# A change to a kernel

A Trainium2 kernel in raw Bass. Each change is traced through the code before it is run; then its result is given, and at the end why.

## The kernel

This version passes the check below. Parts that the changes do not touch are left out, as marked.

~~~python
import concourse.bass as bass
from concourse import mybir
F32 = mybir.dt.float32
BF16 = mybir.dt.bfloat16
F32R = mybir.dt.float32r
U32 = mybir.dt.uint32
ALU = mybir.AluOpType
ACT = mybir.ActivationFunctionType
AX = mybir.AxisListType.X
P = 128
C = 256
CT = C // P
NB, T = 4, 256
TOK = NB * T
TT = TOK // P
HALF = 512
NH = TOK // HALF
# ... lines 18 to 23 left out
def half(h):
    return slice(h * HALF, (h + 1) * HALF)
def tile(i, n=P):
    return slice(i * n, (i + 1) * n)
# ... lines 28 to 31 left out
        self.sem, self.n = nc.alloc_semaphore(name), 0
# ... lines 33 to 36 left out
    def __init__(self, sem, base=0):
        self.sem, self.base, self.total = sem, base, base
    def up(self, n=1):
        self.total += n
        return self.sem
    def at(self, n):
        return self.sem, self.base + n
class Kernel:
    def __init__(self, nc, d, out):
# ... lines 46 to 48 left out
        self.v_steps, self.a_steps = Steps(nc, "vector_steps"), Steps(nc, "scalar_steps")
        self.fences = nc.alloc_semaphore("stage_fence")
        self.pairs = [nc.alloc_psum_tensor(f"bank{i}", [P, 2, 512], F32) for i in range(4)]
        self.banks = [self.pairs[i // 2][:, i % 2, :] for i in range(8)]
        b = self.buf
        self.XT, self.XC = b("residual", [P, CT, TOK]), b("conditioned", [P, CT, TOK])
        self.ident, self.identb = b("ident", [P, P]), b("identb", [P, P], BF16)
# ... lines 56 to 83 left out
    def at(self, base):
        self.base = base
# ... lines 86 to 97 left out
    def vcol(self, name, n=0):
        at = self.d["vec_offsets"][name] + n
        return self.vecs[:, at:at + 1]
# ... lines 101 to 110 left out
def mm(e, out, pairs, start=True, stop=True):
    last = None
    for n, (lhs, rhs) in enumerate(pairs):
        last = e.matmul(out, lhs, rhs, start=start and n == 0, stop=stop and n == len(pairs) - 1, skip_group_check=True)
    return last
# ... lines 116 to 119 left out
    for at, (l, ct) in enumerate(jobs):
# ... lines 121 to 166 left out
    l, ct = job
# ... lines 168 to 172 left out
    for l, ct in jobs:
# ... lines 174 to 214 left out
    for ct in range(CT):
        last = e.scalar_tensor_tensor(dst[:, ct, half(h)], src[:, ct, half(h)], k.vcol(wname, ct), rs[:, half(h)], ALU.mult, ALU.mult)
# ... lines 217 to 257 left out
    h, ct = q // 2, q % 2
# ... lines 259 to 262 left out
    h, ct = q // 2, q % 2
# ... lines 264 to 274 left out
    h, ct = q // 2, q % 2
# ... lines 276 to 285 left out
    h, ct = q // 2, q % 2
# ... lines 287 to 347 left out
        e.activation(db, db, ACT.Exp, scale=-1.0).then_inc(k["first_inverse"].up(), 1)
# ... lines 349 to 357 left out
    e.activation(wv, wv, ACT.Exp, scale=-1.0).then_inc(k["decay_exp"].up(), 1)
# ... lines 359 to 370 left out
    ct = q % 2
# ... lines 372 to 377 left out
    ct = q % 2
# ... lines 379 to 439 left out
    m, banks = k.linear, k.banks
# ... lines 441 to 514 left out
    for ct in range(CT):
# ... lines 516 to 523 left out
        last = e.scalar_tensor_tensor(m.o[:, c, half(h)], m.o[:, c, half(h)], m.w12[:, c:c + 1], m.rs[:, half(h)], ALU.mult, ALU.mult)
# ... lines 525 to 562 left out
    m, banks = k.linear, k.banks
# ... lines 564 to 619 left out
def linear_tensor(k, e):
    m, banks = k.linear, k.banks
# ... lines 622 to 640 left out
    for n in range(m.UNITS + 1):
# ... lines 642 to 699 left out
        if n < m.UNITS and n % 2 == 0:
# ... lines 701 to 703 left out
            e.matmul(banks[1][:, P:2 * P], m.kt[s % 2][:, :], m.values(n), start=True, stop=True, skip_group_check=True).then_inc(k["l0_state"].up(), 1)
# ... lines 705 to 707 left out
        last = e.matmul(banks[2][:, :], m.wsq[:, c, :], a[:, :], start=c == 0, stop=c == CT - 1, skip_group_check=True)
    last.then_inc(k["square_sums"].up(), 1)
    e.wait_ge(*k["normed"].at(4))
    for ct in range(CT):
# ... lines 712 to 721 left out
        last = e.transpose(k.banks[6 + tt // 4][0:n, tile(tt % 4)], src[:, tt, :], k.ident[:, :])
# ... lines 723 to 728 left out
        last = k.v_tick()
# ... lines 730 to 793 left out
def top1_sync(k, e):
# ... lines 795 to 799 left out
    e.dma_start(m.sorted.rearrange("(s p) c -> p s c", p=P), m.zero[:, :].unsqueeze(1).to_broadcast([P, m.BLOCKS, C])).then_inc(k["m0_cleared"].up(16), 16)
# ... lines 801 to 807 left out
def top1_places(k, e):
    m, banks, E = k.top1, k.banks, k.top1.E
# ... lines 810 to 830 left out
    e.tensor_tensor(m.begin[:, :], m.ends[:, :], m.tiles[:, :], ALU.subtract).then_inc(st, 1)
# ... lines 832 to 841 left out
    e.tensor_tensor(m.beyond[:, :, :], m.slots().unsqueeze(2).to_broadcast([P, m.BLOCKS, E]),
                    m.ends[:, :].unsqueeze(1).to_broadcast([P, m.BLOCKS, E]), ALU.is_ge).then_inc(st, 1)
# ... lines 844 to 853 left out
def top1_shared_add(k, e, part):
    for c in range(CT):
        for h in range(NH):
            o = k.XT[:, c, half(h)]
            e.wait_ge(*k["m0_shared_down"].at(4 * part + 4))
            e.tensor_tensor(o, o, k.banks[c * NH + h][:, :], ALU.add).then_inc(k["m0_shared_added"].up(), 1)
def top1_vector(k, e):
    m, banks = k.top1, k.banks
# ... lines 862 to 898 left out
def top1_scalar(k, e):
    m, banks = k.top1, k.banks
# ... lines 901 to 903 left out
    for tt in range(TT):
        e.wait_ge(*k["m0_turned"].at(tt // 2 * 2 + 2))
        e.activation(m.xtok[:, tt, :], banks[1 + tt // 2][:, tt % 2 * C:(tt % 2 + 1) * C], ACT.Copy, scale=m.gate[:, tt:tt + 1]).then_inc(k["m0_x_ready"].up(), 1)
# ... lines 907 to 910 left out
    def x_out(s):
# ... lines 912 to 914 left out
        e.copy(flat(m.xs[s % 2][:, :, :]), banks[0][:, 0:C]).then_inc(k["m0_xs"].up(), 1)
    x_out(0)
    for s in range(m.BLOCKS + 2):
# ... lines 918 to 925 left out
        if o >= 0:
# ... lines 927 to 930 left out
            e.copy(m.o[i][:, :], banks[6 + o % 2][:, 0:C]).then_inc(k["m0_out"].up(), 1)
        o = s - 1
        if 0 <= o < m.BLOCKS:
# ... lines 934 to 936 left out
            e.copy(flat(m.ht[o % 2][:, :, :]), banks[1][:, :]).then_inc(k["m0_ht"].up(), 1)
# ... lines 938 to 953 left out
        at = bass.IndirectOffsetOnAxis(ap=m.row_at[:, s:s + 1], axis=0)
# ... lines 955 to 965 left out
    m, banks, F = k.top1, k.banks, k.top1.F
# ... lines 967 to 974 left out
    for bank, w in ((banks[6], m.before()), (banks[7], k.ones[:, :])):
# ... lines 976 to 1043 left out
class Banded:
# ... lines 1045 to 1050 left out
    def __init__(self, k):
# ... lines 1052 to 1075 left out
        self.rows = k.nc.dram_tensor("b_values", [NB, 3 * self.Q + T, C], F32).ap()
# ... lines 1077 to 1082 left out
def banded_sync(k, e):
# ... lines 1084 to 1091 left out
    e.dma_start(m.rows[:, 0:first, :].rearrange("b r c -> r b c"), m.zero[:, :].unsqueeze(1).to_broadcast([first, NB, C])).then_inc(k["store_b_zero"].up(16), 16)
    e.wait_ge(*k["b_vg_out"].at(1))
    for i in range(2):
        e.dma_start(m.vw[64 * i + 48:64 * i + 64, :, :], m.vg[:, :].unsqueeze(1).to_broadcast([m.NG, TOK // 32, C])).then_inc(k["load_b_vg"].up(16), 16)
# ... lines 1096 to 1121 left out
def banded_vector(k, e):
    m, banks = k.banded, k.banks
# ... lines 1124 to 1128 left out
    for h in range(NH):
        e.wait_ge(*k["b_mean"].at(h + 1))
        mean = m.rs[:, half(h)].unsqueeze(1).to_broadcast([P, CT, HALF])
        e.tensor_tensor(m.xn[:, :, half(h)], k.XC[:, :, half(h)], mean, ALU.subtract).then_inc(k["b_centred"].up(), 1)
# ... lines 1133 to 1136 left out
    for i in range(2):
        e.tensor_copy(m.kw[i][:, :, 3 * m.Q:], banks[3][:, tile(i, m.NG)].unsqueeze(1).to_broadcast([P, m.NW, m.NG])).then_inc(k["b_kg_out"].up(), 1)
# ... lines 1139 to 1141 left out
    for n in range(m.GROUPS + 1):
        if n < m.GROUPS:
# ... lines 1144 to 1150 left out
            e.tensor_tensor(s, scores, wide(0, n), ALU.subtract).then_inc(k["b_shifted"].up(), 1)
# ... lines 1152 to 1167 left out
def banded_keys(k, e, n, bank):
# ... lines 1169 to 1176 left out
    for i in range(3):
        e.copy(kw[:, :, 2 - i:, tile(i, m.Q)], src[:, :, 0:m.W - 2 + i, :]).then_inc(k["b_keys"].up(), 1)
def banded_queries(k, e, n, bank):
# ... lines 1180 to 1183 left out
    e.copy(m.qs[:, :], bank[:, :]).then_inc(k["b_queries"].up(), 1)
def banded_scalar(k, e):
    m, banks = k.banded, k.banks
# ... lines 1187 to 1196 left out
    for tt in range(TT):
        e.wait_ge(*k["b_values"].at(tt + 1))
        e.copy(m.values()[:, tt, :], banks[tt % 3][:, 0:C]).then_inc(k["b_values_out"].up(), 1)
    banded_keys(k, e, 0, banks[5])
    for n in range(m.GROUPS + 2):
        o = n - 2
        if o >= 0:
# ... lines 1204 to 1206 left out
            e.copy(flat(m.pt[o % 2][:, :, :]), banks[2][:, :]).then_inc(k["b_turned_out"].up(), 1)
        if n < m.GROUPS:
            s = m.s[n % m.NS][:, :, :]
            e.wait_ge(*k["b_shifted"].at(n + 1))
            e.activation(s, s, ACT.Exp, scale=0.25).then_inc(k["b_exp"].up(), 1)
# ... lines 1212 to 1214 left out
        if o >= 0:
# ... lines 1216 to 1221 left out
            for i in range(4):
                rows = slice(32 * i, 32 * i + 32)
                dst = m.o4[rows, 2 * hh:2 * hh + 2, h * HALF + g * P:h * HALF + (g + 1) * P].rearrange("p a (w q) -> p w a q", q=m.Q)
                e.copy(dst, mixed[rows, :, 2 * i:2 * i + 2, :]).then_inc(k["b_out"].up(), 1)
# ... lines 1226 to 1229 left out
def banded_pool(k, e):
# ... lines 1231 to 1239 left out
    for h in range(NH):
        conditioned(k, e, 2, h)
        e.tensor_tensor(k.XT[:, :, half(h)], k.XT[:, :, half(h)], k.XC[:, :, half(h)], ALU.add).then_inc(k["b_residual"].up(), 1)
# ... lines 1243 to 1246 left out
def banded_tensor(k, e):
    m, banks = k.banded, k.banks
    for h in range(NH):
        conditioned(k, e, 2, h)
        mm(e, banks[h][:, :], [(k.ones[:, :], k.XC[:, c, half(h)]) for c in range(CT)]).then_inc(k["b_sum"].up(), 1)
# ... lines 1252 to 1356 left out
        after = k.base
# ... lines 1358 to 1385 left out
def lora_vector(k, e):
    m, banks, E = k.lora, k.banks, k.lora.E
# ... lines 1388 to 1397 left out
    e.tensor_tensor(pr, pr, bc(st[:, 0, :]), ALU.subtract).then_inc(k["r_shifted"].up(), 1)
# ... lines 1399 to 1424 left out
    for h in range(NH):
        background = wkv_vector(k, e, [(4 + h, 0), (4 + h, 1)])
        for c in range(CT):
# ... lines 1428 to 1430 left out
            e.tensor_tensor(m.md[c][:, :], m.maskx[:, 1, c, :], m.maskx[:, 0, c, :], ALU.subtract).then_inc(k.v_steps.sem, 1)
# ... lines 1432 to 1469 left out
def lora_scalar(k, e):
    m, banks = k.lora, k.banks
# ... lines 1472 to 1475 left out
    for h in range(NH):
# ... lines 1477 to 1479 left out
        for c in range(CT):
            for i in range(2):
                e.wait_ge(*k["r_spread"].at(6 * h + 2 * c + i + 1))
                e.copy(m.maskx[:, i, c, :], banks[m.SELX[h][c][i]][:, :]).then_inc(k["r_spread_out"].up(), 1)
        for i in range(2):
            e.wait_ge(*k["r_spread"].at(6 * h + 4 + i + 1))
            e.copy(m.rwb[:, i, :], banks[m.SEL[h][i]][:, :]).then_inc(k["r_spread_out"].up(), 1)
# ... lines 1487 to 1499 left out
        at = {u: n for n, u in enumerate(m.order())}
# ... lines 1501 to 1505 left out
def lora_tensor(k, e):
    m, banks, FT = k.lora, k.banks, k.lora.FT
# ... lines 1508 to 1511 left out
    at = {u: n for n, u in enumerate(units)}
    def low_products(h, c):
        for b, w in zip(m.LOW[h][c], (m.a1, m.a3)):
            mm(e, banks[b][:, :], [(w[:, x, tile(c)], k.XC[:, x, half(h)]) for x in range(CT)]).then_inc(k["r_low"].up(), 1)
# ... lines 1516 to 1530 left out
        bank = banks[m.DOWN[h][c]][:, :]
# ... lines 1532 to 1581 left out
    e.wait_ge(*k["residual"].at(7))
# ... lines 1583 to 1678 left out
def grouped_centre(k, e, g):
# ... lines 1680 to 1686 left out
    e.tensor_tensor(heads, heads, m.mean[:, :].unsqueeze(2).to_broadcast([P, CT * (m.R + 1), D]), ALU.subtract).then_inc(k["g_centred"].up(), 1)
# ... lines 1688 to 1695 left out
def grouped_rotate(k, e, f, j):
# ... lines 1697 to 1711 left out
    e.tensor_tensor(o, o, turn[:, :], ALU.subtract if j < 4 else ALU.add).then_inc(k["g_rotated"].up(), 1)
# ... lines 1713 to 1742 left out
def grouped_add(k, e, l, c):
# ... lines 1744 to 1746 left out
    if l >= m.STEPS - 2 and c == CT - 1:
        e.drain().then_inc(k["residual"].up(), 1)
# ... lines 1749 to 1806 left out
def grouped_copy(k, e, f, j):
    m, n = k.grouped, 5 * f + j
    bank = k.banks[(9 * f + j) % 2]
# ... lines 1810 to 1813 left out
    e.activation(m.q[f % 2][:, j, :], bank[:, :], ACT.Copy, scale=k.vcol("g_qn_w" if j else "g_kn_w")).then_inc(k["g_copied"].up(), 1)
def grouped_variance(k, e, f, j):
# ... lines 1816 to 1819 left out
    e.activation(m.rs[:, j, :], k.banks[2][:, :], ACT.Identity, scale=1.0 / m.D, bias=k.eps_col(1e-6)).then_inc(k["g_variance"].up(), 1)
# ... lines 1821 to 1824 left out
def grouped_root(k, e, f, first, last):
    rs = k.grouped.rs[:, first:last, :]
    e.wait_ge(*k["g_logged"].at(f + 1))
    e.activation(rs, rs, ACT.Exp, scale=-0.5).then_inc(k["g_root"].up(), 1)
# ... lines 1829 to 1835 left out
def grouped_normal(k, e, a, u):
# ... lines 1837 to 1839 left out
    for i, cols in enumerate((slice(0, P), slice(P, m.W))):
        e.activation(s[:, cols], s[:, cols], ACT.Copy, scale=m.st[:, 2, c + i:c + i + 1]).then_inc(k["g_normal"].up(), 1)
def grouped_turned_out(k, e, a, b, j):
# ... lines 1843 to 1846 left out
    e.copy(m.pt[n % 2][:, :], k.banks[5][:, :]).then_inc(k["g_turned_out"].up(), 1)
def grouped_tanh(k, e, f, i):
# ... lines 1849 to 1852 left out
    e.activation(m.th[f % 2][:, i, :], k.banks[(9 * f + 5 + i) % 2][:, :], ACT.Tanh, scale=0.5).then_inc(k["g_tanh"].up(), 1)
# ... lines 1854 to 1908 left out
def grouped_project(k, e, f, j):
# ... lines 1910 to 1913 left out
    bank = grouped_free(k, e, f, j)
    mm(e, bank[:, :], [(m.wqk[:, c, hd * D:(hd + 1) * D], k.XC[:, c, half(f % 2)]) for c in range(CT)]).then_inc(k["g_projected"].up(), 1)
def grouped_project_gate(k, e, f, i):
    m, D = k.grouped, k.grouped.D
    e.wait_ge(*k["load_g_gv"].at(16 * (f // 2 + 1)))
    bank = grouped_free(k, e, f, 5 + i)
    mm(e, bank[:, :], [(m.wgv[:, c, i * D:(i + 1) * D], k.XC[:, c, half(f % 2)]) for c in range(CT)]).then_inc(k["g_gate"].up(), 1)
# ... lines 1921 to 1928 left out
        at = (f % 2) * 4 + x
        last = mm(e, k.banks[7][:, tile(x)], [(k.XC[:, c, tile(at)], m.wgv[:, c, m.R * D:(m.R + 1) * D]) for c in range(CT)])
# ... lines 1931 to 1937 left out
def grouped_scores(k, e, a, u):
# ... lines 1939 to 1941 left out
    bank = k.banks[3 + n % 2]
# ... lines 1943 to 1946 left out
    e.matmul(bank[:, P:P + T], q[:, P:T], kk, start=False, stop=True, skip_group_check=True).then_inc(k["g_scores"].up(), 1)
# ... lines 1948 to 1953 left out
        last = e.transpose(k.banks[5][:, tile(hd)], m.pp[4 * b + hd][:, tile(j)], k.ident[:, :])
    last.then_inc(k["g_turned"].up(), 1)
def grouped_mix(k, e, a, b, j):
# ... lines 1957 to 1961 left out
    e.matmul(k.banks[6][:, :], m.v[a % 2][:, tile(2 * b + j // 2)], m.pt[n % 2][:, :], start=j < 2, stop=j != 1, skip_group_check=True).then_inc(k["g_mixed"].up(), 1)
# ... lines 1963 to 2001 left out
class Quantised:
    I = 704
# ... lines 2004 to 2007 left out
    def __init__(self, k):
        b, I, IT, ROWS = k.buf, self.I, self.IT, self.ROWS
# ... lines 2010 to 2014 left out
        self.raw = [b(f"q_raw{i}", [P, 4 * C]) for i in range(2)]
# ... lines 2016 to 2027 left out
def quantised_chunk(k, e, i):
# ... lines 2029 to 2031 left out
    if i < 3:
        e.dma_start(m.raw[i % 2][:, :].rearrange("p (o c) -> p o c", c=C), d["q_rows1"][:, 4 * i:4 * i + 4, :]).then_inc(k[f"load_q_rows{i % 2}"].up(16), 16)
    else:
        e.dma_start(m.raw[i % 2][:, 0:m.I], d["q_rows2"][:, i - 3, :]).then_inc(k[f"load_q_rows{i % 2}"].up(16), 16)
def quantised_greatest(k, e, i):
    m = k.quantised
    raw, ws = m.raw[i % 2], m.ws[:, :, :]
    e.wait_ge(*k[f"load_q_rows{i % 2}"].at(16 * (i // 2 + 1)))
    if i < 3:
        n = min(4, m.OT - 4 * i)
        dst, src = ws[:, 0, 4 * i:4 * i + n], raw[:, 0:n * C].rearrange("p (o c) -> p o c", c=C)
    else:
        dst, src = ws[:, 0, m.OT + i - 3:m.OT + i - 2], raw[:, 0:m.I]
# ... lines 2045 to 2050 left out
def quantised_weights(k, e, i):
# ... lines 2052 to 2055 left out
    else:
        src, dst, inv = m.w2f[:, :, :], m.w2t[:, :, :], m.inv[:, 2 * m.I:m.ROWS * P].unsqueeze(1).to_broadcast([P, m.IT, C])
# ... lines 2058 to 2075 left out
def quantised_vector(k, e):
    m, banks, I = k.quantised, k.banks, k.quantised.I
    e.wait_ge(*k["load_q_scales"].at(16))
    for n in range(TT + 7):
        tt = n - 7
        if 0 <= tt < TT:
# ... lines 2082 to 2086 left out
            if tt % 4 == 3:
                e.drain().then_inc(k["residual"].up(), 1)
# ... lines 2089 to 2114 left out
def quantised_scalar(k, e):
    m, banks, I = k.quantised, k.banks, k.quantised.I
    pb = [banks[5][:, :].bitcast(BF16), banks[6][:, :].bitcast(BF16)]
    for n in range(TT + 6):
        tt = n - 5
        if 0 <= tt < TT:
# ... lines 2121 to 2124 left out
            e.copy(flat(m.hqt[i][:, 0:m.IT - 1, :]), pb[1][:, 0:(m.IT - 1) * P]).then_inc(k["q_ht_out"].up(), 1)
            e.copy(m.hqt[i][0:64, m.IT - 1, :], pb[1][0:64, (m.IT - 1) * P:m.IT * P]).then_inc(k["q_ht_out"].up(), 1)
        tt = n - 2
        if 0 <= tt < TT:
# ... lines 2129 to 2132 left out
            e.copy(flat(m.xqt[i][:, :, :]), pb[0][:, 0:C]).then_inc(k["q_xt_out"].up(), 1)
        tt = n
        if 0 <= tt < TT:
# ... lines 2136 to 2138 left out
            e.copy(m.xt[tt % 2][:, :], banks[4][:, 0:C]).then_inc(k["q_rows_out"].up(), 1)
        tt = n - 4
        if 0 <= tt < TT:
# ... lines 2142 to 2144 left out
            e.activation(m.hb[tt % 2][:, :], m.tmp[tt % 2][:, :], ACT.Identity, bias=k.eps_col(-ROUND)).then_inc(k["q_hidden_bytes"].up(), 1)
# ... lines 2146 to 2153 left out
        if 0 <= tt < TT:
# ... lines 2155 to 2157 left out
            e.activation(m.xb[tt % 2][:, :], m.xt[tt % 2][:, :], ACT.Identity, bias=k.eps_col(-ROUND)).then_inc(k["q_rows_bytes"].up(), 1)
def quantised_tensor(k, e):
    m, banks, I = k.quantised, k.banks, k.quantised.I
    pb = [banks[5][:, :].bitcast(BF16), banks[6][:, :].bitcast(BF16)]
    for n in range(TT + 7):
        tt = n - 6
        if 0 <= tt < TT:
# ... lines 2165 to 2167 left out
            for c in range(CT):
                last = e.transpose(banks[3][:, tile(c)], m.ob[tt % 2][:, tile(c)], k.ident[:, :])
# ... lines 2170 to 2181 left out
        if 0 <= tt < TT:
# ... lines 2183 to 2186 left out
            for c in range(CT):
                last = e.transpose(banks[4][:, tile(c)], k.XC[:, c, tile(tt)], k.ident[:, :])
# ... lines 2189 to 2212 left out
                    e.wait_ge(*k["q_up_out"].at(3 * (tt - 1) + b + 1))
                mm(e, banks[b][:, 0:w], [(m.xqt[tt % 2][:, c, :], m.w1t[:, c, c_:c_ + w]) for c in range(CT)]).then_inc(k["q_up"].up(), 1)
class Selective:
    EI, N, ET = 512, 16, 4
    NP = 8
    NBU = 4
    JOBS = [(h, et, np) for h in range(NH) for et in range(4) for np in range(8)]
    def __init__(self, k):
        b, ET, N, EI = k.buf, self.ET, self.N, self.EI
        k.at(k.low)
        self.win, self.wsk, self.wout = b("s_win", [P, CT, EI]), b("s_wsk", [P, CT, EI]), b("s_wout", [P, ET, C])
        self.wd1, self.wd2, self.wbc = b("s_wd1", [P, ET, P]), b("s_wd2", [P, 1, EI]), b("s_wbc", [P, ET, 2 * N])
        self.an = b("s_an", [P, ET, N])
        self.u, self.dl, self.du, self.sp = [b(n, [P, ET, TOK]) for n in ("s_u", "s_dl", "s_du", "s_sp")]
        self.y, self.sk = self.dl, self.sp
        self.bc3, self.pick3 = b("s_bc3", [6 * N, TOK], BF16), b("s_pick3", [6 * N, 2 * N], BF16)
        self.rs, self.r1 = b("s_rs", [P, TOK]), b("s_r1", [P, TOK])
        self.rest = [b(f"s_rest{i}", [2 * N, HALF]) for i in range(2)]
# ... lines 2231 to 2246 stand in the diff
    for a, name in ((m.wd1, "s_wd1"), (m.wd2, "s_wd2"), (m.an, "s_alog"), (m.wbc, "s_wbc"), (m.wsk, "s_wskip"), (m.wout, "s_wout")):
        e.dma_start(a[:, :, :], d[name]).then_inc(k["load_s"].up(16), 16)
def selective_conv(k, e, h, et):
    m = k.selective
    bank, n = k.banks[4 * h + et][:, :].rearrange("p (b t) -> p b t", b=2), 3 * (4 * h + et)
    uo = m.u[:, et, half(h)].rearrange("p (b t) -> p b t", b=2)
    e.wait_ge(*k["s_in_out"].at(4 * h + et + 1))
    for j in range(1, 4):
# ... lines 2255 to 2280 stand in the diff
    e.wait_ge(*k["s_skip_gate"].at(n + 1))
    e.tensor_tensor(m.y[:, et, half(h)], k.banks[6][:, :], m.sk[:, et, half(h)], ALU.mult).then_inc(k["s_outputs"].up(), 1)
def selective_add(k, e, h, ct):
    o = k.XT[:, ct, half(h)]
    e.wait_ge(*k["s_final"].at(2 * h + ct + 1))
    added = k["residual"] if ct == CT - 1 else k["s_added"]
    e.tensor_tensor(o, o, k.banks[0 if h and ct else 7][:, :], ALU.add).then_inc(added.up(), 1)
def selective_vector(k, e):
    m, banks, N, ET = k.selective, k.banks, k.selective.N, k.selective.ET
# ... lines 2290 to 2302 stand in the diff
    for b in range(4):
        e.memset(banks[b][:, :].rearrange("p (b t) -> p b t", t=T)[:, :, 0:1], 0.0).then_inc(k["s_resets"].up(), 1)
    for et in range(ET):
        if et < 2:
            e.wait_ge(*k["s_log"].at(et + 1))
        o = m.dl[:, et, half(0)]
        e.tensor_tensor(o, o, m.sp[:, et, half(0)], ALU.add).then_inc(k["s_delta"].up(), 1)
# ... lines 2310 to 2315 stand in the diff
        if n < last:
            b = flat(m.bu[n % m.NBU][:, :, :])
            e.wait_ge(*k["s_decay"].at(2 * n + 2))
# ... lines 2319 to 2334 stand in the diff
            e.wait_ge(*k["s_spread_c"].at(n))
# ... lines 2336 to 2351 stand in the diff
    def low_out(h):
        e.wait_ge(*k["s_low"].at(h + 1))
# ... lines 2354 to 2360 stand in the diff
    def softplus_log(h):
# ... lines 2362 to 2367 stand in the diff
        e.wait_ge(*k["s_spread_b"].at(r + 1))
        e.copy(m.rep[:, r % 16, :], banks[7][:, :]).then_inc(k["s_rep"].up(), 1)
# ... lines 2370 to 2376 stand in the diff
            x = 2 * np + i
# ... lines 2378 to 2426 stand in the diff
            e.wait_ge(*k["s_skip"].at(q + 1))
            e.wait_ge(*k["s_delta"].at(5 + et_ if h_ else 4))
            if h_:
                e.wait_ge(*k["s_skip_gate"].at(q - 3))
            e.activation(m.th[et_][:, :], banks[7][:, :], ACT.Tanh, scale=0.5).then_inc(k["s_tanh"].up(), 1)
            e.activation(m.sk[:, et_, half(h_)], banks[7][:, :], ACT.Copy, scale=0.5).then_inc(k["s_skip_out"].up(), 1)
        if 27 <= n < 35:
# ... lines 2434 to 2440 stand in the diff
        if first:
            e.wait_ge(*k["s_tanh"].at(q + 1))
            e.wait_ge(*k["s_skip_out"].at(q + 1))
            e.tensor_tensor(th, th, sk, ALU.mult).then_inc(k["s_tanh_skip"].up(), 1)
        else:
# ... lines 2446 to 2456 stand in the diff
                e.tensor_tensor(m.du[:, x, half(1)], o, m.u[:, x, half(1)], ALU.mult).then_inc(k["s_du"].up(), 1)
        if n in m.GATE:
            gate_part(m.GATE.index(n), True)
        if n - 1 in m.GATE:
            gate_part(m.GATE.index(n - 1), False)
        e.wait_ge(*k["s_du"].at(4 * h + et + 1))
        e.wait_ge(*k["s_rep"].at(16 * h + 2 * np + 2))
        if n >= m.NBU:
            e.wait_ge(*k["s_sum"].at(n - m.NBU + 1))
        e.tensor_tensor(m.bu[n % m.NBU][:, :, :], m.rep[:, 2 * np:2 * np + 2, :],
                        m.du[:, et, half(h)].unsqueeze(1).to_broadcast([P, 2, HALF]), ALU.mult).then_inc(k["s_input"].up(), 1)
def selective_tensor(k, e):
# ... lines 2469 to 2480 stand in the diff
            x = N + 2 * np + i
# ... lines 2482 to 2498 stand in the diff
        if x == ET - 1:
            part.then_inc(k["s_final"].up(), 1)
    norm_tensor(k, e, 3, m.sq)
# ... lines 2502 to 2541 stand in the diff
            e.wait_ge(*k["s_weighted"].at(n))
# ... lines 2543 to 2549 stand in the diff
            summed.then_inc(k["s_sum"].up(), 1)
# ... lines 2551 to 2578 stand in the diff
            for x in range(ET - 1):
                project(1, 1, x)
    for ct in range(CT):
        project(1, ct, ET - 1)
class Top4:
    E, I, K = 16, 176, 4
    Q = E * I // P
    SI = 2 * I
    SHARED = 3 * NH
    UNITS = SHARED + Q * NH
    def __init__(self, k):
        k.at(k.selective.end)
        b, E = k.buf, self.E
        self.wr, self.srow, self.revi = b("e_wr", [P, CT, 2 * E]), b("e_row", [P, 2, E]), b("e_revi", [P, TT, E])
        self.sg, self.sd = b("e_sg", [P, CT, 2 * self.SI]), b("e_sd", [P, 3, C])
        k.at(k.low)
        self.rows, self.rows3 = b("e_rows", [E, TOK]), b("e_rows3", [96, TOK], BF16)
        self.lg = b("e_lg", [P, TT, 2 * E])
        self.pr, self.bi, self.hot, self.tk = [b(n, [P, TT, E]) for n in ("e_pr", "e_bi", "e_hot", "e_tk")]
        self.tmp, self.st, self.middle = b("e_tmp", [P, 2, TT, 16]), b("e_st", [P, TT]), b("e_middle", [E, TOK], BF16)
# ... lines 2599 to 2606 left out
    def shared_rows(self, n):
        return min(P, self.SI - (n // NH) * P)
# ... lines 2609 to 2640 left out
def top4_vector(k, e):
    m, banks, E = k.top4, k.banks, k.top4.E
    pr, bi, hot, tk, st = m.pr[:, :, :], m.bi[:, :, :], m.hot[:, :, :], m.tk[:, :, :], m.st
    def bc(a):
        return a.unsqueeze(2).to_broadcast([P, TT, E])
    def rowb(n):
        return m.srow[:, n, :].unsqueeze(1).to_broadcast([P, TT, E])
    def settled():
        e.wait_ge(k.v_steps.sem, k.v_tick())
    for h in range(NH):
        e.wait_ge(*k["e_x_high"].at(h + 1))
        e.tensor_tensor(m.xs[1][:, :, half(h)], k.XC[:, :, half(h)], m.xs[0][:, :, half(h)], ALU.subtract).then_inc(k["e_x_low"].up(), 1)
# ... lines 2653 to 2660 left out
    e.tensor_tensor(pr, pr, bc(st[:, :]), ALU.subtract).then_inc(k["e_shifted"].up(), 1)
# ... lines 2662 to 2680 left out
    for h in range(NH):
        e.wait_ge(*k["e_rows_turned"].at(h + 1))
        e.tensor_copy(r[:, half(h)], banks[2 + h][0:E, :]).then_inc(k["e_rows_out"].up(), 1)
    e.wait_ge(*k["e_rows_out"].at(NH))
# ... lines 2685 to 2687 left out
    e.tensor_tensor(r, r, m.rows3[0:E, :], ALU.subtract).then_inc(k.v_steps.sem, 1)
    settled()
    e.tensor_copy(m.middle[:, :], r).then_inc(k.v_steps.sem, 1)
    settled()
    e.tensor_copy(m.rows3[32:32 + E, :], m.middle[:, :])
    e.tensor_tensor(r, r, m.middle[:, :], ALU.subtract).then_inc(k.v_steps.sem, 1)
# ... lines 2694 to 2696 left out
    for n in range(m.K - 1, m.UNITS + 1):
        x = n - 1 - m.SHARED
        if x >= 0:
            hi, lo = m.h[x % 4]
            e.wait_ge(*k["e_hidden_high"].at(x + 1))
            e.tensor_tensor(lo[:, :], m.s[(n - 1) % 4][:, :], hi[:, :], ALU.subtract).then_inc(k["e_hidden_low"].up(), 1)
# ... lines 2703 to 2711 left out
    for h in range(NH):
        e.wait_ge(*k["e_down"].at(m.UNITS - 1 + h))
        for c in range(CT):
            add_residual(k, e, h, c, banks[c * NH + h])
def top4_split(k, e, q):
# ... lines 2717 to 2720 left out
    e.copy(m.wsp[q % 2][0][:, :, :, :], m.wgu[q % 4][:, :, :, :]).then_inc(k["e_weights_high"].up(), 1)
    if q >= 4:
        e.wait_ge(*k["e_down"].at(m.SHARED + 2 * (q - 4) + 2))
    e.copy(m.wdsp[q % 4][0][:, :], m.wd[q % 4][:, :]).then_inc(k["e_weights_high"].up(), 1)
def top4_scalar(k, e):
    m, banks, E = k.top4, k.banks, k.top4.E
    pr = m.pr[:, :, :]
    for h in range(NH):
        conditioned(k, e, 7, h)
        e.copy(m.xs[0][:, :, half(h)], k.XC[:, :, half(h)]).then_inc(k["e_x_high"].up(), 1)
# ... lines 2731 to 2733 left out
    e.activation(pr, pr, ACT.Abs).then_inc(k["e_abs"].up(), 1)
# ... lines 2735 to 2737 left out
    def spread_out(n):
        x = n - m.SHARED
        if 0 <= x < m.UNITS - m.SHARED:
            e.wait_ge(*k["e_spread"].at(x + 1))
            if x >= 4:
                e.wait_ge(*k["e_masked"].at(x - 3))
            e.copy(m.cf[x % 4][:, :], banks[4 + 2 * (n % 2)][:, :]).then_inc(k["e_spread_out"].up(), 1)
    for n in range(m.UNITS + 1):
        x = n - 1 - m.SHARED
        if x >= 0:
# ... lines 2748 to 2750 left out
            e.copy(m.h[x % 4][0][:, :], m.s[(n - 1) % 4][:, :]).then_inc(k["e_hidden_high"].up(), 1)
        if n < m.UNITS:
# ... lines 2753 to 2761 left out
            spread_out(n + 1)
            if n >= m.SHARED and n % 2 == 0 and n + 2 < m.UNITS:
                top4_split(k, e, (n - m.SHARED) // 2 + 1)
def top4_pool(k, e):
    m = k.top4
    e.memset(m.rows3[:, :], 0.0).then_inc(k["e_zeroed"].up(), 1)
    for q in range(m.Q):
        e.wait_ge(*k["e_weights_high"].at(2 * q + 1))
        e.tensor_tensor(m.wsp[q % 2][1][:, :, :, :], m.wgu[q % 4][:, :, :, :], m.wsp[q % 2][0][:, :, :, :], ALU.subtract).then_inc(k["e_weights_low"].up(), 1)
        e.wait_ge(*k["e_weights_high"].at(2 * q + 2))
        e.tensor_tensor(m.wdsp[q % 4][1][:, :], m.wd[q % 4][:, :], m.wdsp[q % 4][0][:, :], ALU.subtract).then_inc(k["e_weights_low"].up(), 1)
def top4_tensor(k, e):
    m, banks = k.top4, k.banks
# ... lines 2775 to 2785 left out
    for n in range(m.UNITS + 2):
        if n < m.UNITS:
            gate, up, h = banks[4 + 2 * (n % 2)], banks[5 + 2 * (n % 2)], n % 2
            if n < m.SHARED:
                if n >= 2:
                    e.wait_ge(*k["e_product"].at(n - 1))
                f, rows, x = (n // 2) * P, m.shared_rows(n), [k.XC[:, c, half(h)] for c in range(CT)]
# ... lines 2793 to 2805 left out
        if n == 3:
            e.wait_ge(*k["e_coefficients"].at(1))
            for tt in range(TT):
                turned = e.transpose(banks[2 + tt // 4][0:m.E, tile(tt % 4)], m.pr[:, tt, :], k.ident[:, :])
# ... lines 2810 to 2812 left out
            e.wait_ge(*k["e_rows_out"].at(NH))
        for o in (() if n < 3 else (0, 1) if n == 3 else (n - 2,)):
# ... lines 2815 to 2820 left out
            for c in range(CT):
                if o < m.SHARED:
                    rows = m.shared_rows(o)
                    pairs = [(m.sd[0:rows, o // 2, tile(c)], m.s[o % 4][0:rows, :])]
                else:
                    x = o - m.SHARED
                    pairs = split_pairs([[p[:, tile(c)] for p in m.wdsp[x // 2 % 4]]], [[p[:, :] for p in m.h[x % 4]]])
# ... lines 2828 to 2831 left out
def build_program(nc, d, out):
# ... lines 2833 to 2835 left out
    k.quantised, k.selective = Quantised(k), Selective(k)
# ... lines 2837 to 2904 left out
    for h in range(NH):
        sync.wait_ge(*k["residual"].at(15 + h))
        sync.dma_start(k.out[:, :, half(h)], k.XT[:, :, half(h)]).then_inc(k["stored"].up(16), 16)
    sync.wait_ge(*k["stored"].at(32))
def _constants(np):
# ... lines 2910 to 2930 left out
    diag = np.where(j <= i, 0.0, -1e30).astype(np.float32)
# ... lines 2932 to 2937 left out
        for ct in range(2):
# ... lines 2939 to 2976 left out
    ofs, at = {}, 0
# ... lines 2978 to 3044 left out
~~~

## The check

Each version is built for the chip and then run in the instruction-level simulator with its race detector on. The run must end, and the outputs must be finite and agree with the reference within bounds. A version can fail by a data race, a semaphore race, a deadlock, NaN or inf, wrong values, a read of memory that it has not written, or a refusal by the build. The simulator fills memory that was never written with NaN and refuses most reads of bytes that still belong to an earlier tile.

## Change 1, to the kernel above

~~~diff
--- before.py
+++ after.py
@@ -2231,16 +2231,17 @@
         self.middle = [b(f"s_middle{i}", [2 * N, HALF], BF16) for i in range(2)]
         low = k.base
         self.sq = b("s_sq", [P, CT, TOK])
-        self.up = [[b(f"s_up{h}{et}", [P, 2, T + 3]) for et in range(ET)] for h in range(NH)]
         k.at(low)
         self.rep = b("s_rep", [P, N, HALF])
         k.at(max(k.base, low + 2 * 4 * TOK + 8 * 2080))
         self.bu = [b(f"s_bu{i}", [P, 2, HALF]) for i in range(self.NBU)]
         self.th, self.diag = [b(f"s_th{i}", [P, HALF]) for i in range(4)], b("s_diag", [P, ET, P])
         self.end = k.base
-    SKIP = [4, 6, 8, 10, 17, 19, 21, 23]
-    OUT = [6, 9, 11, 13, 20, 22, 24, 26]
-    GATE = [8, 11, 22, 24, 26, 28, 30, 32]
+    SKIP = [5, 7, 16, 19, 33, 35, 49, 52]
+    OUT = [7, 10, 19, 22, 35, 38, 52, 55]
+    GATE = [8, 12, 21, 25, 37, 40, 54, 57]
+    RAW, ABS = [10, 12, 13, 14], [12, 14, 15, 16]
+    STEP = [23, 24, 27, 28, 29, 30, 31, 32]
 def selective_sync(k, e):
     m, d = k.selective, k.d
     e.dma_start(m.win[:, :, :], d["s_win"]).then_inc(k["load_s_in"].up(16), 16)
@@ -2255,26 +2256,25 @@
         if j > 1:
             e.wait_ge(*k["s_conv"].at(n + j - 1))
         e.scalar_tensor_tensor(uo[:, :, j:T], bank[:, :, 0:T - j], k.vcol("s_conv", et * 4 + 3 - j), uo[:, :, j:T], ALU.mult, ALU.add).then_inc(k["s_conv"].up(), 1)
-def selective_rows(k, e, h):
+def selective_rows(k, e):
     m, N = k.selective, k.selective.N
-    bank, rest, middle = k.banks[4 + 2 * h][0:2 * N, :], m.rest[h][:, :], m.middle[h][:, :]
-    e.wait_ge(*k["s_bc"].at(h + 1))
+    bank, rest, middle = k.banks[4][0:2 * N, :], m.rest[0][:, :], m.middle[0][:, :]
+    e.wait_ge(*k["s_bc"].at(1))
     e.wait_ge(*k["s_picks"].at(3))
-    e.tensor_copy(m.bc3[0:2 * N, half(h)], bank).then_inc(k.v_steps.sem, 1)
+    e.tensor_copy(m.bc3[0:2 * N, half(0)], bank).then_inc(k.v_steps.sem, 1)
     e.wait_ge(k.v_steps.sem, k.v_tick())
-    e.tensor_tensor(rest, bank, m.bc3[0:2 * N, half(h)], ALU.subtract).then_inc(k.v_steps.sem, 1)
+    e.tensor_tensor(rest, bank, m.bc3[0:2 * N, half(0)], ALU.subtract).then_inc(k.v_steps.sem, 1)
     e.wait_ge(k.v_steps.sem, k.v_tick())
     e.tensor_copy(middle, rest).then_inc(k.v_steps.sem, 1)
     e.wait_ge(k.v_steps.sem, k.v_tick())
     e.tensor_tensor(rest, rest, middle, ALU.subtract).then_inc(k.v_steps.sem, 1)
-    e.tensor_copy(m.bc3[2 * N:4 * N, half(h)], middle)
+    e.tensor_copy(m.bc3[2 * N:4 * N, half(0)], middle)
     e.wait_ge(k.v_steps.sem, k.v_tick())
-    e.tensor_copy(m.bc3[4 * N:6 * N, half(h)], rest).then_inc(k["s_rows_ready"].up(), 1)
-def selective_positive(k, e, h, et):
+    e.tensor_copy(m.bc3[4 * N:6 * N, half(0)], rest).then_inc(k["s_rows_ready"].up(), 1)
+def selective_positive(k, e, et):
     m = k.selective
-    bank = k.banks[5 - et % 2 if h else et]
-    e.wait_ge(*k["s_abs"].at(4 * h + et + 1))
-    e.tensor_scalar(m.dl[:, et, half(h)], bank[:, :], k.vcol("s_bd2", et), 0.0, ALU.add, ALU.max).then_inc(k["s_positive"].up(), 1)
+    e.wait_ge(*k["s_abs"].at(et + 1))
+    e.tensor_scalar(m.dl[:, et, half(0)], k.banks[et][:, :], k.vcol("s_bd2", et), 0.0, ALU.add, ALU.max).then_inc(k["s_positive"].up(), 1)
 def selective_output(k, e, n):
     m, (h, et) = k.selective, divmod(n, 4)
     e.wait_ge(*k["s_sum"].at(8 * n + 8))
@@ -2290,13 +2290,12 @@
     for i in range(3):
         e.tensor_copy(m.pick3[2 * N * i:2 * N * (i + 1), :], k.ident[0:2 * N, 0:2 * N]).then_inc(k["s_picks"].up(), 1)
     norm_vector(k, e, 3, k.XC, m.rs, "s_norm", k.XC)
+    for h in range(NH):
+        for et in range(ET):
+            selective_conv(k, e, h, et)
     for et in range(ET):
-        selective_conv(k, e, 0, et)
-    for et in range(ET):
-        selective_conv(k, e, 1, et)
-    for et in range(ET):
-        selective_positive(k, e, 0, et)
-    selective_rows(k, e, 0)
+        selective_positive(k, e, et)
+    selective_rows(k, e)
     e.wait_ge(*k["s_rates"].at(1))
     e.tensor_scalar(m.an[:, :, :], m.an[:, :, :], -1.0, None, ALU.mult).then_inc(k["s_rates_ready"].up(), 1)
     e.wait_ge(*k["s_positive"].at(4))
@@ -2310,6 +2309,9 @@
         if et == 0:
             e.wait_ge(*k["s_delta"].at(1))
             e.tensor_tensor(m.du[:, 0, half(0)], o, m.u[:, 0, half(0)], ALU.mult).then_inc(k["s_du"].up(), 1)
+    for et in range(1, 3):
+        e.wait_ge(*k["s_delta"].at(et + 1))
+        e.tensor_tensor(m.du[:, et, half(0)], m.dl[:, et, half(0)], m.u[:, et, half(0)], ALU.mult).then_inc(k["s_du"].up(), 1)
     e.wait_ge(*k["s_resets"].at(4))
     last = len(m.JOBS)
     for n in range(last + 1):
@@ -2319,16 +2321,8 @@
             e.wait_ge(*k["s_input"].at(n + 1))
             e.tensor_tensor_scan(b, flat(k.pairs[n % 2][:, :, :]), b, 0.0, ALU.mult, ALU.add).then_inc(k["s_scanned"].up(), 1)
         if n == 0:
-            for et in range(2):
-                selective_positive(k, e, 1, et)
-            selective_rows(k, e, 1)
-        if n == 1:
-            for et in range(2, ET):
-                selective_positive(k, e, 1, et)
-        if 2 <= n < 5:
-            et = n - 1
-            e.wait_ge(*k["s_delta"].at(et + 1))
-            e.tensor_tensor(m.du[:, et, half(0)], m.dl[:, et, half(0)], m.u[:, et, half(0)], ALU.mult).then_inc(k["s_du"].up(), 1)
+            e.wait_ge(*k["s_delta"].at(4))
+            e.tensor_tensor(m.du[:, 3, half(0)], m.dl[:, 3, half(0)], m.u[:, 3, half(0)], ALU.mult).then_inc(k["s_du"].up(), 1)
         if n >= 1:
             b = flat(m.bu[(n - 1) % m.NBU][:, :, :])
             e.wait_ge(*k["s_scanned"].at(n))
@@ -2336,16 +2330,20 @@
             e.tensor_tensor(b, b, flat(k.pairs[2][:, :, :]), ALU.mult).then_inc(k["s_weighted"].up(), 1)
         if n > 1 and n % 8 == 1 and n < last:
             selective_output(k, e, n // 8 - 1)
-        if n in (42, 46):
-            selective_add(k, e, 0, (n - 42) // 4)
+        if n in (44, 48):
+            selective_add(k, e, 0, (n - 44) // 4)
     condition_vector(k, e, 7, 0)
     selective_output(k, e, 7)
     arrive(k, e)
     for ct in range(CT):
         selective_add(k, e, 1, ct)
 def selective_scalar(k, e):
-    m, banks, ET = k.selective, k.banks, k.selective.ET
+    m, banks, ET, N = k.selective, k.banks, k.selective.ET, k.selective.N
     norm_scalar(k, e, 3, k.XC, m.sq, m.rs, 1e-5, (k["conditioned"], 12))
+    def tap(h, et):
+        e.wait_ge(*k["s_in"].at(4 * h + et + 1))
+        e.activation(m.u[:, et, half(h)], banks[4 * h + et][:, :], ACT.Identity, scale=k.vcol("s_conv", et * 4 + 3),
+                     bias=k.vcol("s_conv_b", et)).then_inc(k["s_in_out"].up(), 1)
     def silu(h, et):
         e.wait_ge(*k["s_conv"].at(3 * (4 * h + et) + 3))
         e.activation(m.u[:, et, half(h)], m.u[:, et, half(h)], ACT.Silu).then_inc(k["s_u"].up(), 1)
@@ -2354,7 +2352,9 @@
         e.copy(m.r1[:, half(h)], banks[5 if h else 0][:, :]).then_inc(k["s_low_out"].up(), 1)
     def absolute(h, et):
         e.wait_ge(*k["s_raw"].at(4 * h + et + 1))
-        e.activation(m.sp[:, et, half(h)], banks[5 - et % 2 if h else et][:, :], ACT.Abs, bias=k.vcol("s_bd2", et)).then_inc(k["s_abs"].up(), 1)
+        e.activation(m.sp[:, et, half(h)], banks[7 if h else et][:, :], ACT.Abs, bias=k.vcol("s_bd2", et)).then_inc(k["s_abs"].up(), 1)
+    def positive(et):
+        e.activation(m.dl[:, et, half(1)], banks[7][:, :], ACT.Relu, bias=k.vcol("s_bd2", et)).then_inc(k["s_late_positive"].up(), 1)
     def softplus_exp(h, et):
         e.wait_ge(*k["s_abs"].at(4 * h + et + 1))
         e.activation(m.sp[:, et, half(h)], m.sp[:, et, half(h)], ACT.Exp, scale=-1.0).then_inc(k["s_abs_exp"].up(), 1)
@@ -2362,6 +2362,9 @@
         e.wait_ge(*k["s_abs_exp"].at(4 * h + 4))
         for x in (slice(0, 1), slice(1, ET)):
             e.activation(m.sp[:, x, half(h)], m.sp[:, x, half(h)], ACT.Ln, bias=k.eps_col(1.0)).then_inc(k["s_log"].up(), 1)
+    def pair_out(p):
+        e.wait_ge(*k["s_spread_b"].at(2 * p + 2))
+        e.copy(m.rep[:, 2 * p:2 * p + 2, :], k.pairs[3][:, :, :]).then_inc(k["s_rep"].up(2), 2)
     def spread_out(r):
         if r >= 16:
             e.wait_ge(*k["s_input"].at(24 + (r - 16) // 2 + 1))
@@ -2370,7 +2373,7 @@
     def decays(n):
         h, et, np = m.JOBS[n]
         if np == 0:
-            e.wait_ge(*k["s_delta"].at(8 if h else et + 1))
+            e.wait_ge(*k["s_delta"].at(4 * h + et + 1))
         if n >= 2:
             e.wait_ge(*k["s_scanned"].at(n - 1))
         for i in range(2):
@@ -2378,49 +2381,67 @@
             e.activation(banks[2 * (n % 2) + i][:, :].rearrange("p (b t) -> p b t", t=T)[:, :, 1:T],
                          m.dl[:, et, half(h)].rearrange("p (b t) -> p b t", t=T)[:, :, 1:T], ACT.Exp,
                          scale=m.an[:, et, x:x + 1]).then_inc(k["s_decay"].up(), 1)
-    for h in range(NH):
-        for et in range(ET):
-            e.wait_ge(*k["s_in"].at(4 * h + et + 1))
-            e.activation(m.u[:, et, half(h)], banks[4 * h + et][:, :], ACT.Identity, scale=k.vcol("s_conv", et * 4 + 3),
-                         bias=k.vcol("s_conv_b", et)).then_inc(k["s_in_out"].up(), 1)
     for et in range(ET):
-        silu(0, et)
+        tap(0, et)
+    silu(0, 0)
+    silu(0, 1)
+    tap(1, 0)
+    tap(1, 1)
+    silu(0, 2)
+    tap(1, 2)
+    silu(0, 3)
     low_out(0)
+    tap(1, 3)
+    silu(1, 0)
+    silu(1, 1)
+    absolute(0, 0)
+    absolute(0, 1)
+    silu(1, 2)
+    absolute(0, 2)
+    absolute(0, 3)
+    silu(1, 3)
     for et in range(ET):
-        absolute(0, et)
-    for et in range(ET):
-        silu(1, et)
+        softplus_exp(0, et)
     e.wait_ge(*k["load_s"].at(96))
     e.activation(m.an[:, :, :], m.an[:, :, :], ACT.Exp).then_inc(k["s_rates"].up(), 1)
-    for et in range(ET):
-        softplus_exp(0, et)
     softplus_log(0)
     low_out(1)
-    spread_out(0)
-    spread_out(1)
+    pair_out(0)
     e.wait_ge(*k["s_rates_ready"].at(1))
     decays(0)
-    absolute(1, 0)
-    absolute(1, 1)
+    pair_out(1)
     decays(1)
-    spread_out(2)
-    spread_out(3)
-    absolute(1, 2)
-    absolute(1, 3)
-    for et in range(ET):
-        e.activation(m.diag[:, et, :], k.ident[:, :], ACT.Copy, scale=k.vcol("s_wd", et)).then_inc(k["s_diag"].up(), 1)
-    for r in range(4, 8):
-        spread_out(r)
+    e.wait_ge(*k["s_bc"].at(2))
+    e.copy(m.rest[1][:, :], banks[4][0:2 * N, :]).then_inc(k["s_late_rows"].up(), 1)
+    pair_out(2)
     for n in range(len(m.JOBS)):
         if n >= 2:
             decays(n)
-        if 5 <= n < 9:
-            softplus_exp(1, n - 5)
-        if n == 10:
+        if n == 2:
+            pair_out(3)
+            for et in range(ET):
+                e.activation(m.diag[:, et, :], k.ident[:, :], ACT.Copy, scale=k.vcol("s_wd", et)).then_inc(k["s_diag"].up(), 1)
+        if 3 <= n < 7:
+            spread_out(2 * n + 2)
+            spread_out(2 * n + 3)
+        if n == 8:
+            e.wait_ge(*k["s_late_rows"].at(1))
+            e.copy(m.bc3[0:2 * N, half(1)], m.rest[1][:, :]).then_inc(k["s_late_high"].up(), 1)
+        if n == 17:
+            e.wait_ge(*k["s_late_rest"].at(1))
+            e.copy(m.middle[1][:, :], m.rest[1][:, :]).then_inc(k["s_late_middle"].up(), 1)
+            e.copy(m.bc3[2 * N:4 * N, half(1)], m.rest[1][:, :])
+        if n == 22:
+            e.wait_ge(*k["s_late_rest"].at(2))
+            e.copy(m.bc3[4 * N:6 * N, half(1)], m.rest[1][:, :]).then_inc(k["s_rows_late"].up(), 1)
+        if n in m.ABS:
+            absolute(1, m.ABS.index(n))
+            positive(m.ABS.index(n))
+        if n in (16, 17):
+            softplus_exp(1, 2 * (n - 16))
+            softplus_exp(1, 2 * (n - 16) + 1)
+        if n == 18:
             softplus_log(1)
-        if 1 <= n < 5:
-            spread_out(2 * n + 6)
-            spread_out(2 * n + 7)
         if n in m.OUT:
             q = m.OUT.index(n)
             h_, et_ = divmod(q, 4)
@@ -2434,7 +2455,7 @@
             spread_out(2 * (n - 27) + 16)
             spread_out(2 * (n - 27) + 17)
 def selective_pool(k, e):
-    m = k.selective
+    m, N = k.selective, k.selective.N
     def gate_part(q, first):
         h, et = divmod(q, 4)
         th, sk = m.th[et][:, :], m.sk[:, et, half(h)]
@@ -2446,11 +2467,17 @@
             e.wait_ge(*k["s_tanh_skip"].at(q + 1))
             e.tensor_tensor(sk, sk, th, ALU.add).then_inc(k["s_skip_gate"].up(), 1)
     for n, (h, et, np) in enumerate(m.JOBS):
-        if 14 <= n < 22:
-            x, o = (n - 14) // 2, m.dl[:, (n - 14) // 2, half(1)]
-            if n % 2 == 0:
+        if n == 13:
+            e.wait_ge(*k["s_late_high"].at(1))
+            e.tensor_tensor(m.rest[1][:, :], m.rest[1][:, :], m.bc3[0:2 * N, half(1)], ALU.subtract).then_inc(k["s_late_rest"].up(), 1)
+        if n == 19:
+            e.wait_ge(*k["s_late_middle"].at(1))
+            e.tensor_tensor(m.rest[1][:, :], m.rest[1][:, :], m.middle[1][:, :], ALU.subtract).then_inc(k["s_late_rest"].up(), 1)
+        if n in m.STEP:
+            x, o = m.STEP.index(n) // 2, m.dl[:, m.STEP.index(n) // 2, half(1)]
+            if m.STEP.index(n) % 2 == 0:
                 e.wait_ge(*k["s_log"].at(4 if x else 3))
-                e.wait_ge(*k["s_positive"].at(4 + x + 1))
+                e.wait_ge(*k["s_late_positive"].at(x + 1))
                 e.tensor_tensor(o, o, m.sp[:, x, half(1)], ALU.add).then_inc(k["s_delta"].up(), 1)
             else:
                 e.wait_ge(*k["s_delta"].at(4 + x + 1))
@@ -2469,12 +2496,18 @@
     m, banks, ET, N = k.selective, k.banks, k.selective.ET, k.selective.N
     def spread_b(r):
         if r >= 16:
-            e.wait_ge(*k["s_skip_out"].at(8))
-            e.wait_ge(*k["s_rows_ready"].at(2))
-        if r:
-            e.wait_ge(*k["s_rep"].at(r))
+            e.wait_ge(*k["s_skip_out"].at(4))
+            e.wait_ge(*k["s_rows_late"].at(1))
+        e.wait_ge(*k["s_rep"].at(r))
         x = r % 16
         mm(e, banks[7][:, :], [(m.pick3[:, x:x + 1].to_broadcast([6 * N, P]), m.bc3[:, half(r // 16)])]).then_inc(k["s_spread_b"].up(), 1)
+    def spread_pair(p):
+        if p:
+            e.wait_ge(*k["s_rep"].at(2 * p))
+        for i in range(2):
+            x = 2 * p + i
+            last = e.matmul(banks[6 + i][:, :], m.pick3[:, x:x + 1].to_broadcast([6 * N, P]), m.bc3[:, half(0)], start=True, stop=True, skip_group_check=True)
+        last.then_inc(k["s_spread_b"].up(2), 2)
     def spread_c(n):
         h, et, np = m.JOBS[n]
         for i in range(2):
@@ -2482,17 +2515,18 @@
             last = e.matmul(banks[4 + i][:, :], m.pick3[:, x:x + 1].to_broadcast([6 * N, P]), m.bc3[:, half(h)], start=True, stop=True, skip_group_check=True)
         last.then_inc(k["s_spread_c"].up(), 1)
     def low(h):
-        e.wait_ge(*k["s_u"].at(4 * h + 4))
-        mm(e, banks[5 if h else 0][:, :], [(m.wd1[:, x, :], m.u[:, x, half(h)]) for x in range(ET)]).then_inc(k["s_low"].up(), 1)
+        if h:
+            e.wait_ge(*k["s_conv"].at(18))
+        for x in range(ET):
+            e.wait_ge(*k["s_u"].at(4 * h + x + 1))
+            last = e.matmul(banks[5 if h else 0][:, :], m.wd1[:, x, :], m.u[:, x, half(h)], start=x == 0, stop=x == ET - 1, skip_group_check=True)
+        last.then_inc(k["s_low"].up(), 1)
     def rows(h):
-        if h == 0:
-            e.wait_ge(*k["s_conv"].at(15))
-        mm(e, banks[4 + 2 * h][0:2 * N, :], [(m.wbc[:, x, :], m.u[:, x, half(h)]) for x in range(ET)]).then_inc(k["s_bc"].up(), 1)
+        mm(e, banks[4][0:2 * N, :], [(m.wbc[:, x, :], m.u[:, x, half(h)]) for x in range(ET)]).then_inc(k["s_bc"].up(), 1)
     def raw(h, et):
-        e.wait_ge(*k["s_low_out"].at(h + 1))
-        if h and et >= 2:
-            e.wait_ge(*k["s_positive"].at(4 + et - 1))
-        mm(e, banks[5 - et % 2 if h else et][:, :], [(m.wd2[:, 0, tile(et)], m.r1[:, half(h)])]).then_inc(k["s_raw"].up(), 1)
+        mm(e, banks[7 if h else et][:, :], [(m.wd2[:, 0, tile(et)], m.r1[:, half(h)])]).then_inc(k["s_raw"].up(), 1)
+    def inner(h, et):
+        mm(e, banks[4 * h + et][:, :], [(m.win[:, c, tile(et)], k.XC[:, c, half(h)]) for c in range(CT)]).then_inc(k["s_in"].up(), 1)
     def project(h, ct, x):
         e.wait_ge(*k["s_outputs"].at(4 * h + x + 1))
         part = e.matmul(banks[0 if h and ct else 7][:, :], m.wout[:, x, tile(ct)], m.y[:, x, half(h)], start=x == 0, stop=x == ET - 1, skip_group_check=True)
@@ -2502,40 +2536,37 @@
     e.wait_ge(*k["load_s_in"].at(16))
     for h in range(NH):
         e.wait_ge(*k["normed"].at(6 + h + 1))
-        for et in range(ET):
-            mm(e, banks[4 * h + et][:, :], [(m.win[:, c, tile(et)], k.XC[:, c, half(h)]) for c in range(CT)]).then_inc(k["s_in"].up(), 1)
+        for et in range(ET - h):
+            inner(h, et)
     e.wait_ge(*k["load_s"].at(96))
-    e.wait_ge(*k["s_in_out"].at(8))
     low(0)
+    inner(1, ET - 1)
+    e.wait_ge(*k["s_low_out"].at(1))
     for et in range(ET):
         raw(0, et)
+    e.wait_ge(*k["s_conv"].at(15))
     rows(0)
     low(1)
+    e.wait_ge(*k["s_rows_ready"].at(1))
+    e.wait_ge(*k["s_conv"].at(24))
+    spread_pair(0)
     rows(1)
-    e.wait_ge(*k["s_rows_ready"].at(1))
-    spread_b(0)
-    spread_b(1)
-    raw(1, 0)
-    raw(1, 1)
-    spread_b(2)
-    spread_b(3)
-    raw(1, 2)
-    raw(1, 3)
-    for r in range(4, 8):
-        spread_b(r)
+    spread_pair(1)
+    spread_pair(2)
     last = len(m.JOBS)
     for n in range(last + 1):
-        if n < 4:
-            spread_b(2 * n + 8)
+        if 1 <= n < 5:
+            spread_b(2 * n + 6)
         if 25 <= n < 33:
             spread_b(2 * (n - 25) + 16)
         if n < last:
             if n:
                 e.wait_ge(*k["s_weighted"].at(n))
             else:
-                e.wait_ge(*k["s_positive"].at(8))
+                e.wait_ge(*k["s_low_out"].at(2))
+                e.wait_ge(*k["s_late_rows"].at(1))
             if n == 32:
-                e.wait_ge(*k["s_rows_ready"].at(2))
+                e.wait_ge(*k["s_rows_late"].at(1))
             spread_c(n)
         if n:
             h, et, np = m.JOBS[n - 1]
@@ -2543,7 +2574,7 @@
             if np == 0 and n > 1:
                 e.wait_ge(*k["s_outputs"].at((n - 1) // 8))
             elif n == 1:
-                e.wait_ge(*k["s_rows_ready"].at(2))
+                e.wait_ge(*k["s_rep"].at(8))
             for i in range(2):
                 summed = e.matmul(banks[6][:, :], k.ident[:, :], m.bu[(n - 1) % m.NBU][:, i, :], start=np == 0 and i == 0,
                                   stop=np == m.NP - 1 and i == 1, skip_group_check=True)
@@ -2551,28 +2582,35 @@
             if np == 4:
                 e.wait_ge(*k["s_diag"].at(4))
                 e.matmul(banks[6][:, :], m.diag[:, et, :], m.u[:, et, half(h)], start=False, stop=False, skip_group_check=True)
-        if n < 4:
-            spread_b(2 * n + 9)
+        if n == 0:
+            spread_pair(3)
+        if 1 <= n < 5:
+            spread_b(2 * n + 7)
         if 25 <= n < 33:
             spread_b(2 * (n - 25) + 17)
         for q, first in enumerate(m.SKIP):
             h, et = divmod(q, 4)
             if n == first:
-                e.wait_ge(*(k["s_skip_out"].at(q) if q else k["s_rep"].at(16)))
+                free = {0: k["s_rep"].at(16), 2: k["s_late_positive"].at(4), 4: k["s_rep"].at(32), 6: k["residual"].at(13)}
+                e.wait_ge(*(free[q] if q in free else k["s_skip_out"].at(q)))
             for c in ((0, 1) if n == first and q == 0 else (n - first,) if n - first in (0, 1) and q else ()):
                 part = e.matmul(banks[7][:, :], m.wsk[:, c, tile(et)], k.XC[:, c, half(h)], start=c == 0, stop=c == CT - 1, skip_group_check=True)
                 if c == CT - 1:
                     part.then_inc(k["s_skip"].up(), 1)
-        if 37 <= n < 45:
-            ct, x = divmod(n - 37, 4)
-            if n == 37:
-                e.wait_ge(*k["s_rep"].at(32))
-            if n == 41:
+        if n in m.RAW:
+            et = m.RAW.index(n)
+            e.wait_ge(*(k["s_late_positive"].at(et) if et else k["s_skip_out"].at(2)))
+            raw(1, et)
+        if 39 <= n < 47:
+            ct, x = divmod(n - 39, 4)
+            if n == 39:
+                e.wait_ge(*k["s_skip_out"].at(6))
+            if n == 43:
                 e.wait_ge(*k["s_added"].at(1))
             project(0, ct, x)
         if 58 <= n < 61:
             if n == 58:
-                e.wait_ge(*k["residual"].at(13))
+                e.wait_ge(*k["s_skip_out"].at(8))
             project(1, 0, n - 58)
         if n == last - 1:
             e.wait_ge(*k["s_scanned"].at(last - 1))
~~~

### Trace

1. Hunks in order.
 - Layout: `self.up` dropped; schedules `SKIP`, `OUT`, `GATE`, `RAW`, `ABS`, `STEP` set.
 - `selective_rows` and `selective_positive` now serve half 0 only.
 - Vector: convs first, `du` for et 1..3 earlier, adds moved to n = 44 and 48.
 - Scalar: taps and silus interleaved; new `positive` (`s_late_positive`), `pair_out` (banks 6 and 7, `s_rep` +2), late split of half 1 through `rest[1]`, `middle[1]`, `bc3`.
 - Pool: two subtractions on `rest[1]` (`s_late_rest`); `dl`/`du` of half 1 follow `STEP`.
 - Tensor: `spread_pair`, per-et `low`, `rows` on bank 4, half-1 `raw` on bank 7, new waits for skip and project.

2. Layout. Is `up` still read? `selective_conv` reads `k.banks[4 * h + et]`, and no printed line uses it. `sq` takes 8192 bytes and `rep` 32768 from the same `low`; the `max` takes low + 32768 over low + 24832, so `bu` stays put.

3. Opening on banks 0 to 7. `inner` counts `s_in` 1..8 in 4h+et order, as do the taps and silus. `low(0)` overwrites bank 0 after `s_u` 1..4, each of which followed three convs. `raw(0, et)` waits `s_low_out` 1, so bank 0 has been read. `rows(0)` takes bank 4 after `s_conv` 15, and `low(1)` bank 5 after 18. `tap(1, 3)` needs `inner(1, 3)`, which follows `low(0)`; that needs only silus placed before `low_out(0)`. No cycle.

4. `spread_pair(0)` writes banks 6 and 7 after `s_conv` 24. `rows(1)` rewrites bank 4 after `s_rows_ready` 1; the vector engine's bank reads were waited through `v_tick` before that. `spread_c(0)` writes banks 4 and 5 after `s_late_rows` 1 and `s_low_out` 2, the last readers. These close.

5. `s_rep` and `s_spread_b`. Pairs 0..3 bring both to 8; `spread_b(8)` at tensor n = 1 waits 8, and scalar n = 3 runs `spread_out(8)`, waiting 9. At n = 4 the last is r = 15, and scalar n = 6 brings `s_rep` to 16. Pool n = 7 wants 16. The sum at n = 1 waits `s_rep` 8, so bank 6 has been copied out. The +2 on a compute instruction departs from the Trainium skill's overview, which gives compute semaphores steps of one; whether the builder objects is not visible here.

6. Could bank 7 deadlock in the middle? Tensor n = 10 runs `raw(1, 0)` after `s_skip_out` 2, made at scalar n = 10. Scalar n = 12 consumes it. Tensor n = 12 waits `s_late_positive` 1 (scalar 12), n = 13 waits 2 (scalar 14), n = 14 waits 3 (scalar 15). Scalar 15 needs `s_scanned` 14, job 13, whose inputs need sums through job 9 and spreads already issued. Scalar 15 also needs `s_raw` 7, issued at tensor 13. It advances. `SKIP[2]` = 16 waits value 4 from scalar 16.

7. Late skip and project. Tensor n = 33 waits `s_rep` 32 from scalar 34, whose last spread is issued at tensor 32. Tensor 43 waits `s_added` 1 from vector 44; that needs `spread_c(43)`, issued earlier in tensor 43. n = 49 waits `residual` 13, from vector 48, with the projects done at tensor 46. n = 58 waits `s_skip_out` 8, from scalar 55. These close.

8. `sk` aliases `sp` and `y` aliases `dl`. `OUT` for half 1 at 35, 38, 52, 55 waits `s_delta` 5..8; pool makes them at n = 23, 27, 29, 31 after `s_log` 3 or 4 and `s_late_positive`. Job 32 needs `s_delta` 5 and `s_du` 5, from pool 23 and 24. Ordered.

9. The late split, buffer `rest[1]`.
 - Scalar writes it from bank 4 (`s_late_rows`), and at n = 8 copies it to `bc3[0:32]` (`s_late_high`).
 - Pool n = 13 waits `s_late_high` 1 and subtracts in place, raising `s_late_rest` to 1.
 - Scalar n = 17 waits that, then issues `e.copy(m.middle[1][:, :], m.rest[1][:, :]).then_inc(k["s_late_middle"].up(), 1)` followed by `e.copy(m.bc3[2 * N:4 * N, half(1)], m.rest[1][:, :])`, the latter with no increment.
 - Pool n = 19 runs `e.wait_ge(*k["s_late_middle"].at(1))` and then writes `m.rest[1][:, :]` in place.

10. Question: does anything hold pool's write at n = 19 until the second scalar copy has read `rest[1]`? `s_late_middle` becomes 1 when the first copy completes; the second comes after it on the scalar queue. The Trainium skill's architecture page says that engines run in parallel and are ordered only through semaphores, so scalar FIFO order does not restrain pool.

11. Other pool waits before that write: at n = 18, `s_du` 3, `s_rep` 6 (already past) and `s_sum` 15. `s_sum` 15 covers job 14, whose decay was issued at scalar n = 14. Gates fall at 8, 12 and 21 with seconds at 9, 13 and 22, so none between supplies a later scalar event. The first scalar increment after the unsignalled copy is at n = 18, awaited by pool only at n = 23 (`s_log`). Nothing orders the read of `rest[1]` with the subtraction.

12. Is it close in time as well? Scalar 17 opens with `s_scanned` 16 (job 15), while pool may stand at n = 19 once job 14 is summed, so pool can be waiting on `s_late_middle` and start just as the second copy starts. The same bytes, partitions 0..31 by 2048 bytes, are read by scalar and written by pool.

13. The remainder of the chain: scalar n = 22 waits `s_late_rest` 2 before its last copy, and tensor half-1 spreads wait `s_rows_late` 1. Those are ordered.

14. Weighing. Banks, counts and possible cycles close. The unsignalled second copy at scalar n = 17 leaves a write-after-read on `rest[1]` against pool n = 19, unordered on every schedule. The likely first failure is a data race there; the step of two is a lesser doubt.

Verdict before the run: it fails with a data race (chance of passing: 12 in 100).

### Result

The version failed with a data race.

~~~text
RaceCondition: Single-core race (core 0)
WRITE(s_rest1_285) without proper synchronization with prior op READ(s_rest1_285) which is Activation instruction #1047, but this WRITE is only synchronized with Activation instructions through #1046.
Prior Instruction I-10590 : ACT TensorCopy out=[dt.bfloat16@s_bc3_280_set+33280:[[1024, 32], [1, 512]]] in=[dt.float32@s_rest1_285_set:[[512, 32], [1, 512]]] 
Current Instruction I-10904 :  PL TensorTensor wait:S[s_late_middle]>=1 out=[dt.float32@s_rest1_285_set:[[512, 32], [1, 512]]] in=[dt.float32@s_rest1_285_set:[[512, 32], [1, 512]], dt.bfloat16@s_middle1_287_set:[[512, 32], [1, 512]]] op=AluOpType.subtract  update:S[s_late_rest]++1
~~~

## Trying a fix

Steps 9 to 11 found this fault. The read is the unsignalled `m.bc3[2 * N:4 * N, half(1)]` copy, Activation #1047, I-10590. Pool's subtraction, I-10904, waits `s_late_middle` at 1 and is synchronized only through #1046. A second counted increment must cover that read.

~~~diff
--- before.py
+++ after.py
@@ -2431,5 +2431,5 @@
             e.wait_ge(*k["s_late_rest"].at(1))
             e.copy(m.middle[1][:, :], m.rest[1][:, :]).then_inc(k["s_late_middle"].up(), 1)
-            e.copy(m.bc3[2 * N:4 * N, half(1)], m.rest[1][:, :])
+            e.copy(m.bc3[2 * N:4 * N, half(1)], m.rest[1][:, :]).then_inc(k["s_late_middle"].up(), 1)
         if n == 22:
             e.wait_ge(*k["s_late_rest"].at(2))
@@ -2472,5 +2472,5 @@
             e.tensor_tensor(m.rest[1][:, :], m.rest[1][:, :], m.bc3[0:2 * N, half(1)], ALU.subtract).then_inc(k["s_late_rest"].up(), 1)
         if n == 19:
-            e.wait_ge(*k["s_late_middle"].at(1))
+            e.wait_ge(*k["s_late_middle"].at(2))
             e.tensor_tensor(m.rest[1][:, :], m.rest[1][:, :], m.middle[1][:, :], ALU.subtract).then_inc(k["s_late_rest"].up(), 1)
         if n in m.STEP:
~~~

Pool at n = 19 now waits for both scalar copies, so neither read of `rest[1]` can overlap its subtraction. The count of two comes from two copies issued at scalar n = 17, before any step that needs this subtraction, so no cycle is added. No buffer moves. The other `rest[1]` handovers are signalled. The remaining risk is a later fault in the half-1 schedule that the race hid; the traced waits make passing likely. Chance of passing: 77 in 100.

The patched version passed the check.

The run confirms that counting both copies closes the race and that the rest of the changed schedule passes. The patch cures the fault and gives up only the overlap of the second copy with Pool's subtraction; it was not run on a chip. The first try's "A second counted increment must cover that read" is too narrow: moving the one increment to the second copy, with Pool still waiting for 1, is another place to mend, untested.

## Why change 1 failed

A wait for a count covers only work ordered before the increments that it counted. The rule comes from the message and from the Trainium skill's architecture page: unsynchronised access to the same memory is a real hazard. Before the change the half-1 split ran on the vector queue, and its unsignalled copy read `middle`, not the buffer being subtracted.

On a chip the copy could take already subtracted values into `bc3` (not run).

The trace in hindsight. Steps 9 and 10 decided the case and hold. Step 11 has a false detail: "The first scalar increment after the unsignalled copy is at n = 18". `if n in (16, 17):` follows the copy, so `softplus_exp` raises `s_abs_exp` still at n = 17. Its "awaited by pool only at n = 23" is true of `s_log`, but Pool waits sooner for another scalar increment made after the copy: GATE entry 21 makes Pool wait for `s_tanh` 3, raised at scalar n = 19. Both leave the finding standing, as that wait comes after Pool's write at n = 19. Step 3 is loose where it has `low(0)` overwrite bank 0 after `s_u` 1..4: its first matmul waits for `s_u` 1 alone, which is enough, because that silu followed the three convs that read bank 0. The doubt about the step of two in steps 5 and 14 is settled for build and checker: the program was built, and the patched version passes with that step.

To carry over. When work is moved across engines and a buffer is then overwritten, list every read of that buffer on the other engines and check that each is ordered before the write, by the writer's own wait or by another wait ahead of it, not just the read that produced its operand.
